# Reordered end of each layer: the last regular node pair and the four tail node tiles on PE, ACT and DVE

A Trainium2 kernel in raw Bass, reviewed for correctness before it was run.

## The reference

~~~python
import numpy as np
import jax
import jax.numpy as jnp
def _softmax(x, axis=-1):
    return jax.nn.softmax(x, axis=axis)
def _gelu(x):
    return jax.nn.gelu(x, approximate=True)
def _silu(x):
    return jax.nn.silu(x)
def _sigmoid(x):
    return jax.nn.sigmoid(x)
def _layernorm(x, axis=-1, eps=1e-05):
    m = jnp.mean(x, axis=axis, keepdims=True)
    v = jnp.var(x, axis=axis, keepdims=True)
    return (x - m) / jnp.sqrt(v + eps)
def _scatter_add(tgt, idx, src, axis=0):
    return tgt.at[idx].add(src)
def _segment_sum(src, seg, n):
    return jax.ops.segment_sum(src, seg, n)
kernel_name = 'mk_gnn_resnorm_d1_gnn_r32_a475a3'
def setup_inputs(seed: int=0):
    np.random.seed(seed)
    _w = jnp.asarray
    def _rec_inputs():
        import jax
        import jax.numpy as jnp
        _gk = jax.random.key(seed)
        x = -0.000202 + 1 * jax.random.normal(jax.random.fold_in(_gk, 1), (3125, 128), jnp.float32)
        _s = jax.random.randint(jax.random.fold_in(_gk, 2), (25000,), 0, 3125, jnp.int32)
        _d = jax.random.randint(jax.random.fold_in(_gk, 3), (25000,), 0, 3125, jnp.int32)
        _loop = jnp.arange(3125, dtype=jnp.int32)
        src = jnp.concatenate([_s, _d, _loop])
        dst = jnp.concatenate([_d, _s, _loop])
        _o = jnp.argsort(dst, stable=True)
        src = src[_o]
        dst = dst[_o]
        edge_attr_64 = 0.000189758 + 1.00013 * jax.random.normal(jax.random.fold_in(_gk, 11), (53125, 64), jnp.float32)
        return (x, src, dst, edge_attr_64)
    x, src, dst, edge_attr_64 = _rec_inputs()
    def _L0_gnn_setup():
        import jax, jax.numpy as jnp
        import numpy as np
        N_NODES = 50000
        N_EDGES = 25000
        IN_CH = 128
        HID = 128
        EDGE_DIM = 64
        N_LAYERS = 3
        BN_EPS = 1e-05
        LN_EPS = 1e-05
        def _layer_norm(x, g, b):
            mu = jnp.mean(x, axis=-1, keepdims=True)
            var = jnp.mean(jnp.square(x - mu), axis=-1, keepdims=True)
            return (x - mu) * jax.lax.rsqrt(var + LN_EPS) * g + b
        key = jax.random.key(seed)
        ks = jax.random.split(key, 16)
        s = 1.0 / np.sqrt(HID)
        inp = {'feature_vector': jax.random.normal(ks[0], (N_NODES, IN_CH), jnp.float32), 'adj_index': jax.random.randint(ks[1], (2, N_EDGES), 0, N_NODES, jnp.int64) if jax.config.jax_enable_x64 else jax.random.randint(ks[1], (2, N_EDGES), 0, N_NODES, jnp.int32), 'edge_vector': jax.random.normal(ks[2], (N_EDGES, EDGE_DIM), jnp.float32), 'eps': jnp.zeros((N_LAYERS,), jnp.float32), 'edge_W': jax.random.normal(ks[3], (N_LAYERS, EDGE_DIM, IN_CH), jnp.float32) * (1.0 / np.sqrt(EDGE_DIM)), 'edge_b': jnp.zeros((N_LAYERS, IN_CH), jnp.float32), 'W1': jax.random.normal(ks[4], (N_LAYERS, IN_CH, HID), jnp.float32) * s, 'b1': jnp.zeros((N_LAYERS, HID), jnp.float32), 'bn_g': jnp.ones((N_LAYERS, HID), jnp.float32), 'bn_b': jnp.zeros((N_LAYERS, HID), jnp.float32), 'bn_mean': jnp.zeros((N_LAYERS, HID), jnp.float32), 'bn_var': jnp.ones((N_LAYERS, HID), jnp.float32), 'W2': jax.random.normal(ks[5], (N_LAYERS, HID, HID), jnp.float32) * s, 'b2': jnp.zeros((N_LAYERS, HID), jnp.float32), 'ln_g': jnp.ones((HID,), jnp.float32), 'ln_b': jnp.zeros((HID,), jnp.float32)}
        return inp
    _L0_gnn_all = _L0_gnn_setup()
    _L0_gnn_in = {k: v for k, v in _L0_gnn_all.items() if k in ('eps', 'edge_W', 'edge_b', 'W1', 'b1', 'bn_g', 'bn_b', 'bn_mean', 'bn_var', 'W2', 'b2', 'ln_g', 'ln_b')}
    del _L0_gnn_all
    return {'x': x, 'src': src, 'dst': dst, 'edge_attr_64': edge_attr_64, 'L0_gnn_eps': _L0_gnn_in['eps'], 'L0_gnn_edge_W': _L0_gnn_in['edge_W'], 'L0_gnn_edge_b': _L0_gnn_in['edge_b'], 'L0_gnn_W1': _L0_gnn_in['W1'], 'L0_gnn_b1': _L0_gnn_in['b1'], 'L0_gnn_bn_g': _L0_gnn_in['bn_g'], 'L0_gnn_bn_b': _L0_gnn_in['bn_b'], 'L0_gnn_bn_mean': _L0_gnn_in['bn_mean'], 'L0_gnn_bn_var': _L0_gnn_in['bn_var'], 'L0_gnn_W2': _L0_gnn_in['W2'], 'L0_gnn_b2': _L0_gnn_in['b2'], 'L0_gnn_ln_g': _L0_gnn_in['ln_g'], 'L0_gnn_ln_b': _L0_gnn_in['ln_b']}
def reference(x, src, dst, edge_attr_64, L0_gnn_eps, L0_gnn_edge_W, L0_gnn_edge_b, L0_gnn_W1, L0_gnn_b1, L0_gnn_bn_g, L0_gnn_bn_b, L0_gnn_bn_mean, L0_gnn_bn_var, L0_gnn_W2, L0_gnn_b2, L0_gnn_ln_g, L0_gnn_ln_b):
    import jax
    import jax.numpy as jnp
    def _L0_gnn_ref(feature_vector, adj_index, edge_vector, eps, edge_W, edge_b, W1, b1, bn_g, bn_b, bn_mean, bn_var, W2, b2, ln_g, ln_b):
        import jax, jax.numpy as jnp
        import numpy as np
        N_NODES = 50000
        N_EDGES = 25000
        IN_CH = 128
        HID = 128
        EDGE_DIM = 64
        N_LAYERS = 3
        BN_EPS = 1e-05
        LN_EPS = 1e-05
        def _layer_norm(x, g, b):
            mu = jnp.mean(x, axis=-1, keepdims=True)
            var = jnp.mean(jnp.square(x - mu), axis=-1, keepdims=True)
            return (x - mu) * jax.lax.rsqrt(var + LN_EPS) * g + b
        src, dst = (adj_index[0], adj_index[1])
        n = feature_vector.shape[0]
        x = feature_vector
        for k in range(N_LAYERS):
            e = edge_vector @ edge_W[k] + edge_b[k]
            msg = jax.nn.relu(x[src] + e)
            agg = jax.ops.segment_sum(msg, dst, num_segments=n)
            z = (1.0 + eps[k]) * x + agg
            h = z @ W1[k] + b1[k]
            h = (h - bn_mean[k]) * jax.lax.rsqrt(bn_var[k] + BN_EPS) * bn_g[k] + bn_b[k]
            h = jax.nn.relu(h)
            x = h @ W2[k] + b2[k]
            x = jax.nn.relu(_layer_norm(x, ln_g, ln_b))
        return x
    edge_index = jnp.stack([src, dst])
    x = _layernorm(x + _L0_gnn_ref(x, edge_index, edge_attr_64, L0_gnn_eps, L0_gnn_edge_W, L0_gnn_edge_b, L0_gnn_W1, L0_gnn_b1, L0_gnn_bn_g, L0_gnn_bn_b, L0_gnn_bn_mean, L0_gnn_bn_var, L0_gnn_W2, L0_gnn_b2, L0_gnn_ln_g, L0_gnn_ln_b), axis=-1)
    return x
_drawn_inputs = setup_inputs
def setup_inputs(seed=0):
    import zlib
    import numpy as np
    out = dict(_drawn_inputs(seed))
    spreads = {'L0_gnn_eps': (0.0, 2.0),
     'L0_gnn_edge_b': (0.0, 0.1),
     'L0_gnn_b1': (0.0, 0.8),
     'L0_gnn_bn_g': (1.0, 0.2),
     'L0_gnn_bn_b': (0.0, 2.0),
     'L0_gnn_bn_mean': (0.0, 0.8),
     'L0_gnn_bn_var': (1.0, 0.2),
     'L0_gnn_b2': (0.0, 0.8),
     'L0_gnn_ln_g': (1.0, 0.2),
     'L0_gnn_ln_b': (0.0, 0.1)}
    factors = {}
    for name, (base, spread) in spreads.items():
        noise = np.random.default_rng([zlib.crc32(name.encode()), seed]).standard_normal(out[name].shape)
        drawn = base * np.exp(spread * noise) if base else spread * noise
        out[name] = jnp.asarray(drawn.astype(out[name].dtype))
    for name, factor in factors.items():
        out[name] = (out[name] * factor).astype(out[name].dtype)
    return out
~~~

## The kernel before

This version passed the check below.

Parts that the change does not touch are left out, as marked.

~~~python
import concourse.bass as bass
from concourse import mybir
from contextlib import ExitStack
NODES, FEAT, EDGE_FEAT, LAYERS, EDGES = 3125, 128, 64, 3, 53125
EPS = 1e-5
P = 128
BANK_COLS = 512
QUAD = 4
BLOCK_QUADS = 4
BLOCK_TILES = QUAD * BLOCK_QUADS
BLOCK_EDGES = BLOCK_TILES * P
BODIES = -(-EDGES // (2 * BLOCK_EDGES))
BLOCKS = 2 * BODIES
EDGE_TILES = BLOCKS * BLOCK_TILES
EDGES_PAD = EDGE_TILES * P
QUADS = EDGE_TILES // QUAD
SORT_TILES = BODIES * BLOCK_TILES
LAYER_QUADS = BODIES * BLOCK_QUADS
NODE_TILE = -(-NODES // BLOCKS)
NODE_TILES = BLOCKS
NODES_PAD = NODE_TILES * NODE_TILE
SORT_WINDOW = 144
WINDOW = 64
OVERLAP = BANK_COLS - NODE_TILE
GROUP = BANK_COLS // FEAT
GROUPS = -(-NODE_TILES // GROUP)
GROUP_COLS = GROUP * NODE_TILE
B2_PARTS = 3
VECS = 6
SLICES = 25
SLICE = NODES // SLICES
HALF = BLOCK_TILES // 2
FIRST = (0, 1, 2, 3, 5, 6, 8, 9, 11, 13, 14, 16, 17, 19, 21, 22)
SPAN = (3, 4, 4, 5, 4, 5, 5, 5, 5, 4, 5, 4, 5, 4, 3, 3)
SPANS = max(SPAN)
RUNS = (((0, 8), (0, 8), (0, 8), (1, 8), (3, 8)), ((8, 16), (8, 16), (8, 16), (8, 14), (8, 13)))
PAIRS_OF = [sum(b - a for a, b in runs) for runs in RUNS]
PAIRS = max(PAIRS_OF)
CHUNKS = ((0, 8), (8, 14), (14, SLICES))
CHUNK_OF_QUAD = (0, 1, 2, 2)
MIDDLE = 1562
SRT_COLS = LAYERS * FEAT + 2
HOT_COLS = QUAD * (SORT_WINDOW + WINDOW) // 2
EARLY_NODES = 20
TABLE_ROWS = ((0, 96), (96, 112), (112, SLICE))
TAIL = 4
REL_BODY = 10
VISITS = LAYERS * BODIES
MAGIC = 12582912.0
RANK_GROUPS = ((0, 3), (3, 8), (8, BODIES))
RANKS_FROM = {1: 1, 14: 2}
RANK_STEPS = 7
SPLIT_FROM = 32
ATTR_SLOTS = 3
SCAN_PAD = 16
C_MASK, C_FIRST, C_LOW, C_HIGH = 0, 256, 256 + SORT_TILES, 256 + SORT_TILES + SLICES
C_BASE, C_NODE = C_HIGH + SLICES, C_HIGH + SLICES + BODIES
C_COLS = C_NODE + SPANS
# ... lines 59 to 63 left out
def constants():
# ... lines 65 to 67 left out
    c[:, C_FIRST:C_FIRST + SORT_TILES] = np.tile(np.array(FIRST) + MIDDLE, BODIES)
# ... lines 69 to 75 left out
def build(nc, x, attr, src, dst, dst_first, tabs, edge_w, edge_b, vecs, w1, w2, b2, ln_g, ln_b, tables, srt, ep, relrow, kept, hotrow, out):
    f32, i32 = mybir.dt.float32, mybir.dt.int32
    bf16, f16, f8 = mybir.dt.bfloat16, mybir.dt.float16, mybir.dt.float8e4
    ALU, ACT, AX = mybir.AluOpType, mybir.ActivationFunctionType, mybir.AxisListType
    NT = NODE_TILE
    with ExitStack() as ctx:
        def sb(name, shape, dt=f32):
            return ctx.enter_context(nc.sbuf_tensor(name, shape, dt))
        def sem(name):
            return ctx.enter_context(nc.semaphore(name))
# ... lines 86 to 103 left out
        def first_use(n, dt=f32):
            early[0] += n
            return early_words[:, early[0] - n:early[0]].bitcast(dt) if dt != f32 else early_words[:, early[0] - n:early[0]]
        we = sb("we", [EDGE_FEAT, LAYERS, FEAT])
        wf = sb("wf", [P, LAYERS * FEAT])
# ... lines 109 to 180 left out
        def node_buffer(n):
            at = hot_words + n * TAIL * FEAT
            return region[:, at:at + TAIL * FEAT].rearrange("p (h d) -> p h d", h=TAIL)
        x_first = later[0:NT, 2 * QUAD * FEAT:2 * QUAD * FEAT + 4 * FEAT].rearrange("p (s h d) -> p s h d", s=2, h=2)
        x_eps, norm = node_buffer(0)[0:NT], node_buffer(1)[0:NT]
# ... lines 186 to 201 left out
        ps = ctx.enter_context(nc.psum_tensor("ps", [P, 8 * BANK_COLS], f32))
# ... lines 203 to 210 left out
        def rel_cols(b):
            return bank(b)[:, BANK_COLS - P:]
        def tail_zh(h, second):
            return bank(h)[:, second * P:second * P + NT]
        def tail_y(h):
            return ps[0:NT, h * BANK_COLS + 2 * P:h * BANK_COLS + 2 * P + FEAT]
        def x_part(part, s):
            words = xr if part == 1 else xs
            return words[0:SLICE, :].bitcast(bf16)[:, 2 * s * FEAT + (part < 2):2 * (s + 1) * FEAT:2]
        def even_blocks(columns):
# ... lines 221 to 345 left out
        def _(sp):
# ... lines 347 to 433 left out
            with sp.If(general == 0):
                for j in range(BODIES):
                    for q in range(BLOCK_QUADS):
                        staged(j, q)
                        if q == 0 and j >= 3:
                            store_hots(j - 3)
                        if q == 1 and j == REL_BODY:
                            store_rel(0)
                        if j == BODIES - 1:
# ... lines 443 to 459 left out
                for v in range(1, VISITS):
                    l, j = divmod(v, BODIES)
                    for q in range(BLOCK_QUADS):
                        h = q // 2
                        if v + 1 < BODIES and q % 2 == 0:
                            load_rel(v + 1, h)
                        if v <= BODIES and q % 2 == 0:
                            keep_hots(v - 1, h)
                        if BODIES <= v + 1 < VISITS and q % 2 == 1:
                            load_hots(v + 1, h)
                        load_terms(v, q)
                        if l == LAYERS - 1 and j >= 2 and q == 1:
                            load_first(j)
                        if l == LAYERS - 1 and j >= 5 and q == 2:
                            store_out(j - 3)
                        if l >= 1 and j == 0 and q == 1:
                            sp.wait_ge(table_early, 16 * EARLY_NODES * l)
                            sp.wait_ge(g_filled, l * LAYER_QUADS + BLOCK_QUADS)
# ... lines 478 to 481 left out
                    if v == 3:
                        store_rel(1)
                    if l >= 1 and j == 0:
                        for t in range(NODE_TILES - TAIL, NODE_TILES):
                            sp.wait_ge(x_ready, node(l - 1, t) + NODE_TILES)
                            sp.dma_start(tables[l - 1][t * NT:(t + 1) * NT, :], x_cur[:, t, :]).then_inc(table_ready, 16)
# ... lines 488 to 522 left out
        def _(pool):
# ... lines 524 to 543 left out
            with pool.If(general == 0):
                for j in range(BODIES):
# ... lines 546 to 548 left out
                    for q in range(BLOCK_QUADS):
                        pool.wait_ge(es_staged, j * BLOCK_QUADS + q + 1)
                        for t in range(QUAD):
                            c = j * BLOCK_TILES + q * QUAD + t
                            pool.indirect_dma_start(
                                srt, bass.IndirectOffsetOnAxis(ap=pos_i[:, c:c + 1], axis=0),
                                stage_s[:, q, t, :], None).then_inc(scattered[q], 16)
                        if q == 1 and j >= BODIES - BLOCK_QUADS:
                            gather(0, x, 0, j - (BODIES - BLOCK_QUADS))
                for l, source in enumerate([x] + tables):
# ... lines 559 to 578 left out
        def _(act):
# ... lines 580 to 639 left out
            def last_hots(j, h):
                act.wait_ge(relB_loaded[j % 2][h], (j // 2 + 1) * 16)
                if j >= 2:
                    act.wait_ge(hot_kept[j % 2][h], j // 2 * 16)
                    act.wait_ge(g_filled, (j - 2) * BLOCK_QUADS + 2 * (h + 1) + BLOCK_QUADS)
                else:
                    for q in range(BLOCK_QUADS):
                        act.wait_ge(scattered[q], BODIES * 16 * QUAD)
# ... lines 648 to 654 left out
                                     bias=ones[:, :], saturate=False).then_inc(hot_here[j % 2][h], 8)
            def scaled(l, t, h, upto):
                nc.scalar.activation(x_eps[:, h, :], one(x_cur, t), ACT.Identity,
                                     scale=eps1[0:NT, bass.ds(l, 1)]).then_inc(x_eps_ready, 1)
            def hidden(l, t, h, upto, zh=zh_cols):
                wait_alone(act, "act", h_ready, node(l, upto))
                nc.scalar.activation(hT[:, h, :], zh(h, 1), ACT.Relu, scale=bn_scale[:, bass.ds(l, 1)],
                                     bias=bn_bias[:, bass.ds(l, 1)]).then_inc(hT_ready, 1)
            def deviation(l, t, h, upto):
                act.wait_ge(var_ready, node(l, t))
                nc.scalar.activation(std[:, h:h + 1], mean_var[:, h, 1:2], ACT.Sqrt,
                                     bias=eps_col[0:NT, :]).then_inc(std_ready, 1)
            def features(l, t, h, stored):
                wait_alone(act, "act", norm_ready, node(l, t))
                nc.scalar.activation(one(x_cur, t), norm[:, h, :], ACT.Relu).then_inc(x_ready, 1)
                if stored is None:
                    return
                wait_alone(act, "act", x_ready, node(l, t) + NODE_TILES)
                act.dma_start(tables[l][bass.ds(t * NT, NT), :], one(x_cur, t)).then_inc(stored, 16)
            def final_deviation(t, h):
                act.wait_ge(fin_var, t + 1)
                nc.scalar.activation(std[:, TAIL + h:TAIL + h + 1], mean_var[:, TAIL + h, 1:2], ACT.Sqrt,
                                     bias=eps_col[0:NT, :]).then_inc(fin_std, 1)
            def body(l, j, nodes, last=False, final=False, builds=False):
                a, b = (j * 2 - 4, 0), (j * 2 - 3, 1)
                first = NODE_TILES - TAIL
                stored = table_ready if last else table_early
                if nodes:
                    scaled(l, *a, b[0])
                    scaled(l, *b, b[0])
                relus(l, j, 1)
                if builds and not last:
                    last_hots(j + 1, 0)
                relus(l, j, 2)
                if nodes:
                    hidden(l, *a, b[0])
                    hidden(l, *b, b[0])
                if last:
                    for h in range(TAIL):
                        scaled(l, NODE_TILES - TAIL + h, h, None)
                relus(l, j, 3)
                if builds and not last:
                    last_hots(j + 1, 1)
                if nodes:
                    deviation(l, *a, b[0])
                    deviation(l, *b, b[0])
                if not last:
                    relus(l, j + 1, 0)
                else:
                    for h in range(TAIL):
                        hidden(l, first + h, h, first + h, tail_zh)
                if nodes and final:
                    final_deviation(*a)
                    final_deviation(*b)
                elif nodes:
                    features(l, *a, stored)
                    features(l, *b, stored)
            with act.If(general == 0):
                for j in range(BODIES):
                    if j == REL_BODY:
                        act.wait_ge(relT_filled, 1)
                        nc.scalar.activation(relT[:, 0, :], rel_cols(3), ACT.Copy).then_inc(relT_ready, 1)
                    for q in range(BLOCK_QUADS):
                        staged(j, q)
                def layer(l, final):
                    wait_alone(act, "act", x_ready, (l + 1) * NODE_TILES)
                    nc.scalar.activation(w1_cur[:, :], one(w1_all, l), ACT.Copy).then_inc(w1_ready, 1)
                    relus(l, 0, 0)
                    if l == 0:
                        for j in range(BODIES - 1):
                            body(l, j, j >= 2, builds=True)
                    else:
                        with act.Fori(0, 2) as j:
                            body(l, j, False)
                        with act.Fori(2, BODIES - 1) as j:
                            body(l, j, True, final=final)
                    body(l, BODIES - 1, True, last=True, final=final)
                    first = NODE_TILES - TAIL
                    if final:
                        for h in range(TAIL):
                            deviation(l, first + h, h, None)
                            if h >= 1:
                                final_deviation(first + h - 1, h - 1)
                        final_deviation(first + TAIL - 1, TAIL - 1)
                        return
                    deviation(l, first, 0, None)
                    for h in range(1, TAIL):
                        deviation(l, first + h, h, None)
                        features(l, first + h - 1, h - 1, None)
                    features(l, first + TAIL - 1, TAIL - 1, None)
                act.wait_ge(tables_ready, 1)
                act.wait_ge(x_loaded, 16)
                act.sem_inc(x_ready, NODE_TILES)
                for l in range(LAYERS - 1):
# ... lines 749 to 789 left out
        def _(dve):
# ... lines 791 to 857 left out
            def same(a, b, part):
# ... lines 859 to 866 left out
                elif part == 1:
                    step(nc.vector.tensor_tensor(equal, equal, mask.unsqueeze(1).to_broadcast(shape), ALU.mult))
                else:
                    step(nc.vector.tensor_reduce(rank[:, a * BLOCK_TILES:b * BLOCK_TILES],
                                                 scratch[:, 0:n * 256].rearrange("p (c u) -> p c u", u=BLOCK_TILES),
                                                 AX.X, ALU.add))
            def places(a, b, part):
# ... lines 874 to 884 left out
                elif part == 2:
                    step(nc.vector.tensor_tensor(pos_f[:, columns], pos_f[:, columns], rank[:, columns], ALU.add))
                else:
                    nc.vector.tensor_copy(pos_i[:, columns], pos_f[:, columns]).then_inc(pos_ready, 1)
            split_attr(0)
# ... lines 890 to 932 left out
            def bias_part(n):
                left = b2_rows if n == 0 else b2_rest
                step(nc.vector.tensor_copy(b2_part[:, :, :], left[:, :, :]))
                step(nc.vector.scalar_tensor_tensor(b2_split[:, :, :], b2_part[:, :, :], ident[0:B2_PARTS, n:n + 1],
# ... lines 937 to 999 left out
            def build_hots(j, h, first=0, stop=SPANS):
# ... lines 1001 to 1008 left out
                for k in range(first, stop):
                    a, b = RUNS[h][k]
                    at = pair_at(a, k) * P
                    ins = nc.vector.tensor_scalar(
                        hot_g[j % 2][:, h, at:at + (b - a) * P], relB[:, j % 2, h, (a - h * HALF) * P:(b - h * HALF) * P],
                        tab[:, C_NODE + k:C_NODE + k + 1], None, ALU.is_equal, saturate=False)
                if j == 0 and stop == SPANS:
                    ins.then_inc(hot_here[j % 2][h], 16)
                elif stop == SPANS - 1:
# ... lines 1018 to 1029 left out
            def parts(l, j, q):
                at = quad(l, j, q)
                whole, left, last = terms[:, q, :], rest_s[:, q % 2, :], last_s[:, q % 2, :]
                n = QUAD * FEAT
                dve.wait_ge(s_relu, at + 1)
                dve.wait_ge(s_done, at + (BLOCK_QUADS - 1))
                nc.vector.tensor_tensor(left, whole, high(whole, n), ALU.subtract).then_inc(s_rest, 1)
                dve.wait_ge(s_rest, at + 1)
                nc.vector.tensor_tensor(last, left, high(left, n), ALU.subtract).then_inc(s_parts, 1)
            def zero(l, j, h):
                dve.wait_ge(z_summed, l * BLOCKS + (j * 2 + h + 1))
                nc.vector.memset(z_bank(h), 0.0).then_inc(flushed, 1)
            def flush(l, j, h, first=False):
                s = j * 2 + h
                if not first:
                    dve.wait_ge(z_summed, l * BLOCKS + s)
                dve.wait_ge((s_done, p_done)[h], quad(l, j, BLOCK_QUADS) + BLOCK_QUADS)
                if first:
                    nc.vector.tensor_copy(z_sum[:, 0:BANK_COLS], z_bank(h)).then_inc(z_summed, 1)
                else:
                    nc.vector.tensor_tensor(z_sum[:, bass.ds(s * NT, OVERLAP)], z_sum[:, bass.ds(s * NT, OVERLAP)],
                                            z_bank(h)[:, 0:OVERLAP], ALU.add)
                    nc.vector.tensor_copy(z_sum[:, bass.ds(s * NT + OVERLAP, NT)],
                                          z_bank(h)[:, OVERLAP:]).then_inc(z_summed, 1)
            def node_sum(l, t, h, upto, tail=False, zh=zh_cols):
                dve.wait_ge(z_summed, l * BLOCKS + (min(t + 2, BLOCKS) if tail else t + 2))
                dve.wait_ge(xT_ready, node(l, upto))
                nc.vector.tensor_tensor(zT[:, h, :], zh(h, 0), z_sum[:, bass.ds((t + 1) * NT, NT)],
                                        ALU.add).then_inc(z_ready, 1)
            def node_stats(l, t, h, upto, y=y_cols):
                dve.wait_ge(y_ready, node(l, upto))
                nc.vector.bn_stats(stats[:, h, :], y(h)).then_inc(stats_ready, 1)
# ... lines 1062 to 1072 left out
            def final_sum(t, h, loaded, slot):
# ... lines 1074 to 1077 left out
                dve.wait_ge(fin_added, t + 1)
                nc.vector.bn_stats(stats[:, TAIL + h, :], one(x_cur, t)).then_inc(fin_stats, 1)
                dve.wait_ge(fin_stats, t + 1)
                nc.vector.bn_aggr(mean_var[:, TAIL + h, :], stats[:, TAIL + h, :]).then_inc(fin_var, 1)
            def final_norm(t, h):
                dve.wait_ge(fin_std, t + 1)
                nc.vector.reciprocal(rstd[:, TAIL + h:TAIL + h + 1], std[:, TAIL + h:TAIL + h + 1]).then_inc(fin_rstd, 1)
                dve.wait_ge(fin_rstd, t + 1)
                dve.wait_ge(fin_var, t + 1)
                nc.vector.tensor_scalar(one(x_cur, t), one(x_cur, t), mean_var[:, TAIL + h, 0:1],
                                        rstd[:, TAIL + h:TAIL + h + 1], ALU.subtract, ALU.mult).then_inc(fin_ready, 1)
            def end_of_pair(l, j, final, visit):
                a, b = (j * 2 - 4, 0), (j * 2 - 3, 1)
                node_norm(l, *a, b[0])
                node_norm(l, *b, b[0])
                if final:
                    slot, loaded = visit
                    final_sum(*a, loaded, slot)
                    final_sum(*b, loaded, slot)
            def body(l, j, flushes, nodes, builds, last=False, final=None, visit=None):
                a, b = (j * 2 - 4, 0), (j * 2 - 3, 1)
                def turn(q):
                    parts(l, j, q)
                    if q < BLOCK_QUADS - 1:
                        add_s(l, j, q + 1)
                        add_p(l, j, q + 1)
                    elif not last:
                        add_s(l, j + 1, 0)
                        add_p(l, j + 1, 0)
                if builds and j == 2:
                    dve.wait_ge(relT_filled, 2)
                    nc.vector.tensor_copy(relT[0:SORT_TILES - P, 1, :], rel_cols(7)[0:SORT_TILES - P]).then_inc(relT_ready, 1)
                turn(0)
                if final == "later":
                    final_norm(j * 2 - 6, 0)
                    final_norm(j * 2 - 5, 1)
                if flushes:
                    flush(l, j - 1, 0, first=flushes == "first")
                    zero(l, j - 1, 0)
                    flush(l, j - 1, 1)
                    zero(l, j - 1, 1)
                if builds and not last:
                    build_hots(j + 1, 0, 0, 2)
                turn(1)
                if nodes:
                    node_sum(l, *a, b[0])
                    node_sum(l, *b, b[0])
                if builds and not last:
                    build_hots(j + 1, 0, 2, SPANS - 1)
                if builds and j < 2:
                    hots_of(BODIES - 2 + j)
                if builds and j == 1:
                    turn_rel(1)
                turn(2)
                if builds and not last:
                    build_hots(j + 1, 1, 0, 2)
                turn(3)
                if nodes:
                    node_stats(l, *a, b[0])
                    node_stats(l, *b, b[0])
                if builds and not last:
                    build_hots(j + 1, 1, 2, SPANS - 1)
                if nodes and not last:
                    end_of_pair(l, j, final, visit)
            before_branch = done[0]
            with dve.If(general == 0):
                dve.wait_ge(weights_loaded, 16 * 8)
                split_attr(1)
                for part in range(3):
                    same(*RANK_GROUPS[0], part)
                for part in range(4):
                    places(*RANK_GROUPS[0], part)
                for n in range(LAYER_QUADS):
                    staged(n)
                    if n + 2 < LAYER_QUADS:
                        split_attr(n + 2)
                    for start, group in RANKS_FROM.items():
                        if start <= n < start + 3:
                            same(*RANK_GROUPS[group], n - start)
                        elif start + 3 <= n < start + RANK_STEPS:
                            places(*RANK_GROUPS[group], n - start - 3)
                    if n == 8:
                        columns_of_windows()
                        normalisation()
                    if 9 <= n < 9 + B2_PARTS:
                        bias_part(n - 9)
                    g, piece = divmod(n - 2 - 2 * BLOCK_QUADS, BLOCK_QUADS)
                    if g >= 0 and piece < 3:
                        hots_of(g, (0, 1, 3)[piece], (1, 3, 4)[piece])
                        if (g + 1) * BLOCK_TILES == P and piece == 0:
                            turn_rel(0)
                    if SPLIT_FROM <= n < SPLIT_FROM + 3 * len(CHUNKS):
                        split_x(0, [(n - SPLIT_FROM) // 3], [(n - SPLIT_FROM) % 3])
                    if n == 46:
                        build_hots(0, 0, 0, 2)
                    if n == 47:
                        build_hots(0, 0, 2)
                    if n == 49:
                        build_hots(0, 1, 0, 2)
                    if n == 51:
                        build_hots(0, 1, 2)
                dve.wait_ge(ep_taken, LAYER_QUADS + 1)
                for h in range(2):
                    nc.vector.memset(z_bank(h), 0.0).then_inc(flushed, 1)
                hots_of(BODIES - 3, 3)
                dve.sem_inc(tables_ready, 1)
                def nodes_at_end(l, final=False):
                    first = NODE_TILES - TAIL
                    node_sum(l, first, 0, first, True, tail_zh)
                    flush(l, BODIES - 1, 0)
                    node_sum(l, first + 1, 1, first + 1, True, tail_zh)
                    flush(l, BODIES - 1, 1)
                    for h in range(2, TAIL):
                        node_sum(l, first + h, h, first + h, True, tail_zh)
                    end_of_pair(l, BODIES - 1, "later" if final else None, ((BODIES - 1) % 2, 16 * ((BODIES - 1) // 2)))
                    if not final:
                        for h in range(2):
                            zero(l, BODIES - 1, h)
                    def summed(h):
                        if final:
                            j = BODIES + h // 2
                            final_sum(first + h, h, 16 * (j // 2), j % 2)
                    if final:
                        for h in range(2):
                            final_norm(first - 2 + h, h)
                    node_stats(l, first, 0, first, tail_y)
                    for h in range(1, TAIL):
                        node_stats(l, first + h, h, first + h, tail_y)
                        node_norm(l, first + h - 1, h - 1, None, tail_y)
                        summed(h - 1)
                    node_norm(l, first + TAIL - 1, TAIL - 1, None, tail_y)
                    summed(TAIL - 1)
                    if final:
                        for h in range(TAIL):
                            final_norm(first + h, h)
                add_s(0, 0, 0)
                add_p(0, 0, 0)
                for j in range(BODIES):
                    body(0, j, "first" if j == 1 else j > 1, j > 1, True, last=j == BODIES - 1)
                nodes_at_end(0)
                for l in range(1, LAYERS):
                    split_x(l)
                    add_s(l, 0, 0)
                    add_p(l, 0, 0)
                    body(l, 0, False, False, False)
                    body(l, 1, "first", False, False)
                    if l < LAYERS - 1:
                        with dve.Fori(2, BODIES - 1) as j:
                            body(l, j, True, True, False)
                        body(l, BODIES - 1, True, True, False, last=True)
                        nodes_at_end(l)
                    else:
                        for j in range(2, BODIES):
                            body(l, j, True, True, False, last=j == BODIES - 1, final="first" if j == 2 else "later",
                                 visit=(j % 2, 16 * (j // 2)))
                        nodes_at_end(l, True)
            with dve.Else():
                done[0] = before_branch
# ... lines 1236 to 1309 left out
        def _(pe):
# ... lines 1311 to 1340 left out
            def gather(l, j, q):
# ... lines 1342 to 1346 left out
                for t in range(q * QUAD, (q + 1) * QUAD):
                    c = (t % QUAD) * FEAT
                    for k in range(SPAN[t]):
                        at = pair_at(t, k) * P
                        for part in range(3):
                            ins = nc.tensor.matmul(bank(q)[:, c:c + FEAT], hot_g[v % 2][0:SLICE, h, at:at + P],
                                                   x_part(part, FIRST[t] + k), start=k == 0 and part == 0,
                                                   stop=k == SPAN[t] - 1 and part == 2, skip_group_check=True)
                ins.then_inc(g_filled, 1)
            def cleared(l, b):
                pe.wait_ge(flushed, l * BLOCKS + b + 1)
            def scatter_s(l, j, q, col):
                v = l * BODIES + j
                whole, left, last = terms[:, q, :], rest_s[:, q % 2, :], last_s[:, q % 2, :]
                pe.wait_ge(hs_ready, v * BLOCK_QUADS + q + 1)
                pe.wait_ge(s_parts, v * BLOCK_QUADS + q + 1)
                for t in range(QUAD):
                    for part in (high(whole, QUAD * FEAT), high(left, QUAD * FEAT), high(last, QUAD * FEAT)):
                        ins = nc.tensor.matmul(ps[:, bass.ds(col, SORT_WINDOW)], part[:, t * FEAT:(t + 1) * FEAT],
                                               hot_s[:, q % 2, t * SORT_WINDOW:(t + 1) * SORT_WINDOW], start=False, stop=False, skip_group_check=True)
                ins.then_inc(s_done, 1)
            def scatter_p(l, j, q, col):
                v = l * BODIES + j
                pe.wait_ge(hp_ready, v * BLOCK_QUADS + q + 1)
                pe.wait_ge(p_relu, v * BLOCK_QUADS + q + 1)
                for t in range(QUAD):
                    ins = nc.tensor.matmul(ps[:, bass.ds(col, WINDOW)],
                                           terms[:, BLOCK_QUADS + q, t * FEAT:(t + 1) * FEAT],
                                           hot_p[:, q % 2, t * WINDOW:(t + 1) * WINDOW], start=False, stop=False,
                                           skip_group_check=True)
                ins.then_inc(p_done, 1)
            def transposed(l, t, h, zh=zh_cols):
                pe.wait_ge(x_eps_ready, node(l, t))
                nc.tensor.matmul(zh(h, 0), x_eps[:, h, :], ident[0:NT, 0:NT],
                                 start=True, stop=True, skip_group_check=True).then_inc(xT_ready, 1)
            def hidden(l, t, h, upto, zh=zh_cols):
                pe.wait_ge(w1_ready, l + 1)
                pe.wait_ge(z_ready, node(l, upto))
                nc.tensor.matmul(zh(h, 1), w1_cur[:, :], zT[:, h, :],
                                 start=True, stop=True, skip_group_check=True).then_inc(h_ready, 1)
            def output(l, t, h, upto, y=y_cols):
                pe.wait_ge(hT_ready, node(l, upto))
                nc.tensor.matmul(y(h), ones_b[0:B2_PARTS, 0:NT], b2_split[:, l, :], start=True, stop=False,
                                 skip_group_check=True)
                nc.tensor.matmul(y(h), hT[:, h, :], w2_all[:, l, :],
                                 start=False, stop=True, skip_group_check=True).then_inc(y_ready, 1)
            def turn_rel(piece, b):
                pe.wait_ge(relc_ready, piece + 1)
                nc.tensor.matmul(rel_cols(b), relc[:, piece * P:(piece + 1) * P], ident[:, :], start=True, stop=True,
                                 skip_group_check=True).then_inc(relT_filled, 1)
            def body(l, j):
                nodes, last = j >= 2, j == BODIES - 1
                a, b = (j * 2 - 4, 0), (j * 2 - 3, 1)
                first = NODE_TILES - TAIL
                def column(k):
                    return nc.values_load_multi_w_load_instructions(
                        col_i[0:1, j, k:k + 1],
                        engines=[mybir.EngineType.PE], min_val=0,
                        max_val=(BLOCK_QUADS + 2) * BANK_COLS - (WINDOW if k else SORT_WINDOW))[1][0]
                if nodes:
                    transposed(l, *a)
                    transposed(l, *b)
                gather(l, j, 2)
                cleared(l, j * 2)
                col = column(0)
                scatter_s(l, j, 0, col)
                cleared(l, j * 2 + 1)
                scatter_p(l, j, 0, column(1))
                if not last:
                    gather(l, j, 3)
                if nodes:
                    hidden(l, *a, b[0])
                    hidden(l, *b, b[0])
                if last:
                    gather(l, j, 3)
                scatter_s(l, j, 1, col)
                scatter_p(l, j, 1, column(2))
                if not last:
                    gather(l, j + 1, 0)
                if l == 0 and j == 2:
                    pe.wait_ge(relT_ready, 2)
                if nodes:
                    output(l, *a, b[0])
                    output(l, *b, b[0])
                scatter_s(l, j, 2, col)
                scatter_p(l, j, 2, column(3))
                if not last:
                    gather(l, j + 1, 1)
                else:
                    pe.wait_ge(s_added, (l + 1) * LAYER_QUADS + BLOCK_QUADS)
                    for h in range(TAIL):
                        transposed(l, first + h, h, tail_zh)
                scatter_s(l, j, 3, col)
                scatter_p(l, j, 3, column(4))
                if l == 0 and j == 1:
                    turn_rel(1, 7)
                if last:
                    for h in range(TAIL):
                        hidden(l, first + h, h, first + h, tail_zh)
                    for h in range(TAIL):
                        output(l, first + h, h, first + h, tail_y)
            with pe.If(general == 0):
                pe.wait_ge(w_parts, 1)
                for j in range(BODIES):
                    if j == REL_BODY:
                        pe.wait_ge(es_taken, REL_BODY * BLOCK_QUADS + 1)
                        turn_rel(0, 3)
                        pe.wait_ge(relT_ready, 1)
                    for q in range(BLOCK_QUADS):
                        staged(j, q)
                pe.wait_ge(es_taken, LAYER_QUADS + 1)
                for l in range(LAYERS):
                    gather(l, 0, 0)
                    gather(l, 0, 1)
                    if l == 0:
                        pe.wait_ge(tables_ready, 1)
                        pe.wait_ge(ep_taken, LAYER_QUADS + 1)
                    for j in range(BODIES):
                        body(l, j)
            with pe.Else():
                pe.wait_ge(tables_ready, 1)
                with pe.Fori(0, LAYERS) as l:
                    pe.wait_ge(x_eps_ready, l + 1)
                    for g, ts in enumerate(groups()):
                        for t in range(ts.start, ts.stop):
                            c = g * BANK_COLS + (t - ts.start) * NT
                            nc.tensor.matmul(ps[:, c:c + NT], result[:, t, :], ident[0:NT, 0:NT],
                                             start=t == ts.start, stop=False, skip_group_check=True)
                    with pe.Fori(0, BLOCKS) as b:
                        for k in range(BLOCK_QUADS):
                            q = l * QUADS + b * BLOCK_QUADS + k
                            pe.wait_ge(gg_loaded[k], (l * BLOCKS + (b + 1)) * 32)
                            wait_alone(pe, "pe", gg_taken, q + BLOCK_QUADS)
                            for j in range(QUAD):
                                nc.tensor.matmul(bank(7)[:, j * FEAT:(j + 1) * FEAT], ones_b[0:B2_PARTS, :],
                                                 b2_split[:, bass.ds(l + LAYERS, 1), :].rearrange("p a d -> p (a d)"),
                                                 start=True, stop=False, skip_group_check=True)
# ... lines 1484 to 1515 left out
def kernel(**inputs):
# ... lines 1517 to 1554 left out
    args = [nc.dram_tensor(k, v.shape, mybir.dt.from_np(v.dtype), kind="ExternalInput").ap() for k, v in arrays.items()]
    tables = [nc.dram_tensor(f"table{n}_dram", (NODES_PAD, FEAT), mybir.dt.float32, kind="Internal").ap()
              for n in range(LAYERS - 1)]
    srt, ep, relrow, kept, hotrow = [nc.dram_tensor(name, shape, dt, kind="Internal").ap() for name, shape, dt in (
# ... lines 1559 to 1563 left out
    out = nc.dram_tensor("out_dram", (NODES_PAD, FEAT), mybir.dt.float32, kind="ExternalOutput").ap()
# ... lines 1565 to 1568 left out
~~~

## The change

The last body of a layer handles the last regular pair of node tiles and then the four tail tiles. The change lets the tail chain (transpose, sum, hidden) start without waiting for the regular pair's statistics. PE issues all remaining scatters first and then the tail transposes, with the pair's output matmuls filling the gap while DVE adds the tail sums. ACT runs the tail's hidden activations before the pair's deviations, and DVE takes the pair's statistics after the tail sums.

~~~diff
--- before.py
+++ after.py
@@ -694,16 +694,16 @@
                         scaled(l, NODE_TILES - TAIL + h, h, None)
                 relus(l, j, 3)
                 if builds and not last:
                     last_hots(j + 1, 1)
+                if last:
+                    for h in range(TAIL):
+                        hidden(l, first + h, h, first + h, tail_zh)
                 if nodes:
                     deviation(l, *a, b[0])
                     deviation(l, *b, b[0])
                 if not last:
                     relus(l, j + 1, 0)
-                else:
-                    for h in range(TAIL):
-                        hidden(l, first + h, h, first + h, tail_zh)
                 if nodes and final:
                     final_deviation(*a)
                     final_deviation(*b)
                 elif nodes:
@@ -1131,9 +1131,9 @@
                 turn(2)
                 if builds and not last:
                     build_hots(j + 1, 1, 0, 2)
                 turn(3)
-                if nodes:
+                if nodes and not last:
                     node_stats(l, *a, b[0])
                     node_stats(l, *b, b[0])
                 if builds and not last:
                     build_hots(j + 1, 1, 2, SPANS - 1)
@@ -1188,8 +1188,10 @@
                     node_sum(l, first + 1, 1, first + 1, True, tail_zh)
                     flush(l, BODIES - 1, 1)
                     for h in range(2, TAIL):
                         node_sum(l, first + h, h, first + h, True, tail_zh)
+                    for h in range(2):
+                        node_stats(l, first - 2 + h, h, first - 2)
                     end_of_pair(l, BODIES - 1, "later" if final else None, ((BODIES - 1) % 2, 16 * ((BODIES - 1) // 2)))
                     if not final:
                         for h in range(2):
                             zero(l, BODIES - 1, h)
@@ -1424,21 +1426,23 @@
                 if not last:
                     gather(l, j + 1, 0)
                 if l == 0 and j == 2:
                     pe.wait_ge(relT_ready, 2)
-                if nodes:
+                if nodes and not last:
                     output(l, *a, b[0])
                     output(l, *b, b[0])
                 scatter_s(l, j, 2, col)
                 scatter_p(l, j, 2, column(3))
                 if not last:
                     gather(l, j + 1, 1)
-                else:
+                scatter_s(l, j, 3, col)
+                scatter_p(l, j, 3, column(4))
+                if last:
                     pe.wait_ge(s_added, (l + 1) * LAYER_QUADS + BLOCK_QUADS)
                     for h in range(TAIL):
                         transposed(l, first + h, h, tail_zh)
-                scatter_s(l, j, 3, col)
-                scatter_p(l, j, 3, column(4))
+                    output(l, *a, b[0])
+                    output(l, *b, b[0])
                 if l == 0 and j == 1:
                     turn_rel(1, 7)
                 if last:
                     for h in range(TAIL):
~~~

## The check

The check is the build for the chip, then a run in the instruction-level simulator with its race detector on. The run must end, and the outputs must be finite and agree with the reference within bounds. The ways it can end:

A. it passes
B. a data race: two accesses to the same memory (SBUF, PSUM or DRAM) that nothing orders, a PSUM bank conflict among them
C. a semaphore race: a wait that different increments can meet, or an increment or clear that is not ordered with a wait and can change what the wait sees
D. deadlock or hang: instructions wait on each other for ever, whether the build finds the cycle, the simulator stops, or the run times out
E. NaN or inf turns up in an output or on the way
F. wrong values: finite, but they differ from the reference by more than the check allows
G. a read of memory that was never written or still holds another tile's data, or an access out of bounds
H. the build refuses the kernel: no space, an operand or instruction that the hardware rules do not allow, or a check of the builder such as low-precision accumulation
I. the chip stops the program with an error

## The review, before the run

**Numbers.** BODIES is 13, NODE_TILES is 26, TAIL is 4 and `first` is 22. In the last body j = 12, so `a = (20, 0)` and `b = (21, 1)`. The waits on `x_ready` imply that `node(l, t)` is 26·l + t + 1.

**Deadlock.**
- PE now runs scatter 3, the tail transposes, output(20, 21), tail hidden, then tail output.
- DVE runs node_sum(22), flush 0, node_sum(23), flush 1, node_sum(24, 25), then the stats of 20 and 21.
- ACT runs hidden(20, 21), scaled(22..25), relus 3, hidden(22..25), then the deviations of 20 and 21.
- Tail hidden on ACT needs `h_ready`, which needs `z_ready` from node sums that now precede the stats. The deviations need only `var_ready` from DVE, which no longer waits on ACT at that point. No cycle appears.
- node_sum(22) needs 24 flushes in the layer and node_sum(23) needs 25. The flush order supplies both.

**Counter order.** `xT_ready`, `h_ready`, `hT_ready` and `y_ready` still rise in tile order 20, 21, 22 and on. Output(20, 21) precedes the tail outputs on PE.

**`hT[:, 0:2]` reuse.** ACT's tail hidden overwrites what output(20, 21) reads. It waits for `h_ready` at node(22), and that matmul follows both outputs on PE. The Trainium skill's PSUM page states that matmuls complete in program order, and the scatters already rely on it with one increment on the last matmul. Safe.

**`zT[:, 0:2]` reuse.** node_sum(22) waits for `xT_ready` at node(22). That transpose follows hidden(20, 21) on PE. Safe.

**Banks 0–3.** The tail transposes keep their `s_added` wait and only move later. `tail_zh` and `tail_y` of one h share a bank, but each step there waits for the other engine's previous one. Safe.

**z banks.** `flush` still waits for `s_done` and `p_done`, and the zeroing stays after it. Safe.

**Rewriting the `y_cols` bank.** Output(20) needs `hT_ready`, hence `z_ready` from sums issued after the previous pair's norms. Safe.

**Statistics of tiles 20 and 21: the least trusted place.** The old call was `node_stats(l, *a, b[0])` and the same for b. Both passed `upto` = 21, so `dve.wait_ge(y_ready, node(l, upto))` required 26·l + 22. The new call is `node_stats(l, first - 2 + h, h, first - 2)`. Here `upto` is 20 for both h, so the wait is for 26·l + 21.

That count is reached when output(20) finishes. Output(21) raises `y_ready` only to 26·l + 22. So for h = 1, `nc.vector.bn_stats(stats[:, h, :], y(h))` reads `y_cols(1)` with no wait covering the two matmuls that write it.

Nothing earlier on DVE closes the gap:
- the waits on `xT_ready` up to tile 25 are met by transposes that now precede output(20) on PE;
- the flush waits on `s_done` and `p_done` are met by scatters before that;
- `z_summed` and the stats and aggregate semaphores are DVE's own work.

Before the change the wait named tile 21, so the edge existed.

For h = 0 there is a second exposure. Banks 0–3 hold gathers and 4–5 hold the z sums. The `relT_ready` wait just before the first `output` suggests both y slots sit in bank 7. Reading `y_cols(0)` while output(21) writes that bank would then be a bank conflict on the same quadrants.

In time, DVE's two flushes and four sums probably let output(21) finish first. That would hide wrong values, but it does not order the accesses. A detector that takes only the increments a wait needs will report the pair in layer 0. Old finite data sits in `y_cols(1)`, so NaN is unlikely.

**Numerics, shapes and build.** Operands, shapes and formulas are unchanged.

Chances: A 9%, B 83%, C 2%, D 2%, E 0.5%, F 2%, G 1%, H 0.3%, I 0.2%.

Forecast: B.

## The result

The version failed with a data race.

~~~text
PsumBankConflict: PSUM bank conflict (core 0): DVE READ(ps) and the earlier PE WRITE(ps) both use PSUM bank 7, partitions 0-31, and nothing orders them: the earlier instruction is PE instruction #5691 and engine DVE is only synchronized with PE instructions through #5689. Two engines may not access one 2048-byte PSUM bank within the same 32-partition quadrant at the same time, reads included and whether or not their bytes overlap (here partitions 0-120 on PE and 0-120 on DVE): the bank is one single-ported RAM per partition and the hardware does not arbitrate. On trn2 the NEFF runs to completion and NRT reports TRAINIUM_NC_ERROR_TYPE_PSUM_COLLISION (NRT_EXEC_COMPLETED_WITH_ERR, code 1004), a colliding read can return corrupted data and a colliding Activation or DVE write is mostly dropped; measured for every pairing of a PE write, an Activation read or write and a DVE read or write in one block, clean across quadrants and across banks. Order the two with a semaphore wait, or put them on different banks. (neuron-cc's scheduler fences such pairs, in a pass concourse does not run; Tile serializes the accesses to each PSUM bank.)
Prior Instruction I-19614 :  PE Matmult out=[dt.float32@ps_set+3712:[[4096, 121], [1, 128]]] in=[dt.float32@w2_all_set:[[384, 128], [1, 128]], dt.float32@region_set+3968:[[6176, 128], [1, 121]]] start_tensor_calc=False stop_tensor_calc=True tile_size=(128, 128) tile_position=(0, 0)  update:S[y_ready]++1
Current Instruction I-9361 : DVE BNStats wait:S[y_ready]>=21 out=[dt.float32@stats_set:[[156, 121], [1, 6]]] in=[dt.float32@ps_set+3584:[[4096, 121], [1, 128]]]  update:S[stats_ready]++1
~~~

## The repair

A later version passed the same check. Against the failing version:

~~~diff
--- before.py
+++ after.py
@@ -1184,19 +1184,19 @@
                 def nodes_at_end(l, final=False):
                     first = NODE_TILES - TAIL
                     node_sum(l, first, 0, first, True, tail_zh)
                     flush(l, BODIES - 1, 0)
                     node_sum(l, first + 1, 1, first + 1, True, tail_zh)
                     flush(l, BODIES - 1, 1)
                     for h in range(2, TAIL):
                         node_sum(l, first + h, h, first + h, True, tail_zh)
                     for h in range(2):
-                        node_stats(l, first - 2 + h, h, first - 2)
+                        node_stats(l, first - 2 + h, h, first - 1)
                     end_of_pair(l, BODIES - 1, "later" if final else None, ((BODIES - 1) % 2, 16 * ((BODIES - 1) // 2)))
                     if not final:
                         for h in range(2):
                             zero(l, BODIES - 1, h)
                     def summed(h):
                         if final:
                             j = BODIES + h // 2
                             final_sum(first + h, h, 16 * (j // 2), j % 2)
                     if final:
~~~

## Why

**The fault.** The change moves the pair's statistics from `body` into `nodes_at_end` and gives them a new wait. In `body` both calls passed the second tile of the pair: `node_stats(l, *a, b[0])` and `node_stats(l, *b, b[0])`. In the new place they read `node_stats(l, first - 2 + h, h, first - 2)`, so both pass the first tile.

`node_stats` turns that argument into its only wait on PE: `dve.wait_ge(y_ready, node(l, upto))`.

**The arithmetic.** `BODIES` is 13, `NODE_TILES` is 26 and `TAIL` is 4, so `first` is 22. In the last body, with j = 12, tile a is 20 and tile b is 21.

`output` increments `y_ready` once per tile, on its second matmul. The tool prints `wait:S[y_ready]>=21`, which is tile 20 of layer 0. Tile 21 would need 22.

**The reported pair.** On PE, `output(l, *a, b[0])` comes first and `output(l, *b, b[0])` follows it. Each is a bias matmul and then a `w2_all` matmul.

The prior instruction writes `ps_set+3712`, reads `w2_all_set` and raises `y_ready`. 3712 is 7·512 + 128, so it writes bank 7 from column 128. The current instruction reads `ps_set+3584`, which is bank 7 from column 0.

The read is therefore the h = 0 call, on `y_cols(0)`. The write is the second matmul of tile 21. Their bytes are disjoint, but both touch partitions 0-120 of one bank.

A count of 21 proves PE complete only through the output of tile 20. This fits the message that DVE "is only synchronized with PE instructions through #5689", while the conflicting matmul is #5691.

No earlier DVE wait helps. The `xT_ready`, `s_done` and `p_done` waits in `nodes_at_end` are met by matmuls that precede both outputs on PE.

**The second hole.** The h = 1 call has the same wait and reads `y_cols(1)`, which tile 21's matmuls write. That is a read of the result itself with nothing ordering it after the write. The run stopped at the h = 0 pair, so this one was never reported.

**The repair.** One argument changes, from `first - 2` to `first - 1`, for both h. Both waits in layer 0 become 22, so both outputs are complete before DVE takes either tile's statistics from bank 7. This restores the tile that the old calls named.

It is a cure: it orders the two accesses and covers the h = 1 read as well. The later PE matmuls before the next wait are the tail ones, which go to banks 0 to 3.

Giving each tile its own number, `first - 2 + h`, would have ordered h = 1 and left the reported h = 0 conflict in place (not run). The tail calls can pass their own tile, because `tail_y(h)` puts each h in its own bank.

**What is not involved.** The repair keeps the new place of the PE scatters, transposes and outputs, of ACT's tail `hidden`, and of the statistics. The later version passes with all of them, so the reordering is sound under this check.

**Not settled.** The tool calls the PE write the earlier instruction, so in the simulator that matmul came before the read. Whether any value was wrong in the failing version is not shown.

## On a chip

Possibly: the PSUM page of the Trainium skill says that a TensorE write and a VectorE read on one bank and quadrant at once raise `PSUM_COLLISION` (status 1004), and that the colliding read mostly returns wrong data. The h = 1 read could also take stale values if it ran before tile 21's matmuls. Whether the accesses overlap in time on a chip, after DVE's two flushes and four sums, is not shown.

## The review in hindsight

The review was right, in cause and letter. The decisive step was to compare the `upto` argument of the moved call with that of the old one: "Here `upto` is 20 for both h, so the wait is for 26·l + 21." It then checked that no other DVE wait covers `output(21)`.

It also worked out the bank conflict that the tool printed, placing both slots in bank 7 from the `relT_ready` wait, since the definition of `y_cols` is left out.

The tool met the two exposures in the other order. The review led with the h = 1 read, which the printed code proves without `y_cols`, and called the h = 0 read "a second exposure". The loop `for h in range(2)` issues h = 0 first on DVE, so that conflict is met first, and it is the one that rules out a wait per tile.

## What to carry to other kernels

When a consumer is moved and its wait is written anew, compare the new semaphore value with the old one and count which producer instruction it proves complete. For a PSUM read, check that it is ordered against every access by another engine to that bank and quadrant, earlier or later, not only those to the columns being read. Where two results written back to back share a bank and its quadrants, both readers wait for the last of them. Before waiting for results in separate banks one by one, check that nothing else still writes the bank being read.
